# A change to a kernel

A Trainium2 kernel in raw Bass. Each change is traced through the code before it is run; then its result is given, and at the end why.

## The inputs

The reference program's inputs, by name, type and shape:

~~~text
x: float32 [32, 64, 256]
ctx_512: float32 [32, 64, 64]
L0_attn_conv_w: float32 [256, 1, 4]
L0_attn_conv_b: float32 [256]
L0_attn_x_proj_w: float32 [160, 256]
L0_attn_dt_proj_w: float32 [256, 128]
L0_attn_dt_proj_b: float32 [256]
L0_attn_A_log: float32 [256, 16]
L0_attn_D_param: float32 [256]
L0_xattn_Wq: float32 [2048, 256]
L0_xattn_w_kc_q: float32 [16, 128, 192]
L0_xattn_w_kc_kv: float32 [16, 128, 64]
L0_xattn_W_qr: float32 [16, 192, 64]
L0_xattn_W_kr: float32 [16, 64, 64]
L0_xattn_Wo: float32 [256, 2048]
L0_ffn_gate_w: float32 [8, 256]
L0_ffn_w1: float32 [8, 256, 176]
L0_ffn_w2: float32 [8, 176, 256]
L0_ffn_w3: float32 [8, 256, 176]
L0_ffn_sw1: float32 [256, 176]
L0_ffn_sw2: float32 [176, 256]
L0_ffn_sw3: float32 [256, 176]
~~~

## The kernel

This version passes the check below. Parts that the changes do not touch are left out, as marked.

~~~python
import numpy as np
import concourse.bass as bass
import concourse.mybir as mybir
from contextlib import ExitStack
P = 128
D = 256
KD = D // P
T_ALL, SEQ = 2048, 64
GT = 512
NG = T_ALL // GT
TT = GT // P
NB = GT // SEQ
NBP = NB // 2
NS, RANK, TAPS = 16, 128, 4
H, DC, DQ, R = 16, 64, 192, 64
HP = H // 2
QT = 2 * DQ // P
E, HID = 8, 176
MT = -(-((E + 1) * HID) // P)
RING, RING2 = 2, 3
WIDE = KD * QT * P
SLOT3 = 3
REGION = 18 * GT
LOG_FLOOR = 1e-38
EPS = 1e-5
UNITS = [0, 0, 0, 0, 1, 2, 2, 2, 1, 0, 1, 1, 1, 1, 0, 1, 1, 0, 1, 1, 0, 0]
TAIL_AT = (3, 6)
FRONT = [[], ["split", "abs"], ["log1p"], ["series"], ["dt"], [], [], []]
LOG_AT = 2
X3_EARLY = 1
assert len(UNITS) == HP + 1 + MT and sum(UNITS) == NS
def pool_adds(g):
    return FIRST_ADDS if isinstance(g, int) and g == 0 else POOL_ADDS
def states(step, ahead):
    first = sum(UNITS[:step])
    return range(first, first + UNITS[step]) if ahead else range(0)
LN_PARTS = (1, 1, 2)
def ln_var(k):
    return 2 * TT // LN_PARTS[k] + 2
def ln_out(k):
    return 3 * TT // LN_PARTS[k] + 6
CONV_N = KD * TAPS
SPLITS = HP + MT
SP_M, SP_DT, SP_N = 1, 12, 13
SMALL = 1 / 64
SPLIT_N = 4
UNIT_N = 4
TAIL_YT, TAIL_X1, TAIL_N = 2, 4, 4
KV_N = 5
PROD_N = 2 * QT
SM_MAX, SM_N = 1, 2
FOLD_Q = (3, 3, 3, 3, 2, 2)
FOLD_P = {9: 1, 10: 1, 11: 1, 12: 1, 13: 1, 14: 1, 15: 2}
assert sum(FOLD_Q) == H and sum(FOLD_P.values()) == HP
def heads_at(n):
    first = sum(FOLD_Q[:n])
    return range(first, first + sum(FOLD_Q[n:n + 1]))
def pairs_at(n):
    first = sum(k for at, k in FOLD_P.items() if at < n)
    return range(first, first + FOLD_P.get(n, 0))
SPLIT_AT = ((), (None, 0), (1, 2), (3, 4), (5, 6), (7, 8), (9, 10), (11, 12))
SLOTS = 3
ADD_LAG = 2
FIRST_ADDS = (1, 3, 5, 7, 9, 11, 13)
POOL_ADDS = (1, 2)
DOWN_LAG = 7
GATE_N = 29
FFN_N = 2
def before(g, per, s, depth):
    return g * per + max(0, s + 1 - depth)
CREDIT = {"sync": {"out_done": 16},
          "tensor": dict.fromkeys(["pe_hu", "pe_ctx", "pe_sc", "pe_w2", "pe_qp", "pe_at", "pe_comb",
                                   "pe_qb"], 1),
          "scalar": dict.fromkeys(["act_g", "act_hq", "act_b", "act_c"], 1),
          "gpsimd": dict.fromkeys(["pool_at", "pool_act", "pool_hc", "kv"], 1),
          "vector": dict.fromkeys(["x2_ready", "ffn", "unit", "tail", "y_add"], 1)}
CREDIT_OF = {name: c for names in CREDIT.values() for name, c in names.items()}
class Sems(dict):
    def at(self, name, n):
        return self[name], n + CREDIT_OF.get(name, 0)
class Steps:
    def __init__(self, eng, s, name, per):
        self.eng, self.s, self.name, self.per, self.k, self.base = eng, s, name, per, 0, 0
    def start(self, round_):
        assert self.k in (0, self.per), (self.k, self.per)
        self.base, self.k = round_ * self.per, 0
        return self
    def mark(self, instruction):
        self.k += 1
        instruction.then_inc(self.s[self.name], 1)
    def at(self, k):
        return self.s.at(self.name, self.base + k)
    def link(self, instruction):
        self.mark(instruction)
        self.eng.wait_ge(*self.at(self.k))
def build(nc, a, out):
    f32, f32r, bf16 = mybir.dt.float32, mybir.dt.float32r, mybir.dt.bfloat16
    ALU, ACT, AX = mybir.AluOpType, mybir.ActivationFunctionType, mybir.AxisListType
    ctx = ExitStack()
    with ctx:
        def sb(name, shape, dt=f32):
            return ctx.enter_context(nc.sbuf_tensor(name, shape, dt))
        def sem(name):
            return ctx.enter_context(nc.semaphore(name))
# ... lines 105 to 113 left out
        xp_dt = sb("xp_dt", [P, KD, RANK])
        xp_bc = sb("xp_bc", [P, KD, 96])
        dtw = sb("dtw", [RANK, D])
        gate_w = sb("gate_w", [P, KD, E])
        gate_hi, gate_lo = sb("gate_hi", [P, KD, E], f32r), sb("gate_lo", [P, KD, E], f32r)
        prio = sb("prio", [P, E])
        minus_half = sb("minus_half", [P, TT])
        n_mat = sb("n_mat", [P, HP, 2, 4, DC])
        u_mat = sb("u_mat", [P, HP, D])
        w2 = sb("w2", [P, RING2, D])
        w13 = sb("w13", [P, RING, 2, KD, P])
        w_hl = sb("w_hl", [P, SLOT3, 2, WIDE], f32r)
        w13_hl = sb("w13_hl", [P, RING, 2, 2 * KD * P], f32r)
        minus_id = sb("minus_id", [P, P], f32r)
        split_dram = nc.dram_tensor("w_split", (SPLITS, P, 2, WIDE), f32, kind="Internal").ap()
        x_raw = sb("x_raw", [P, TT, D])
        x1 = sb("x1", [P, TT, D])
        x2 = sb("x2", [P, TT, D])
        ln_stats = [sb(f"ln_stats{k}", [P, TT, 6]) for k in range(3)]
        ln_mv = [sb(f"ln_mv{k}", [P, TT, 2]) for k in range(3)]
        ln_s = [sb(f"ln_s{k}", [P, 3, TT]) for k in range(3)]
        conv_in = sb("conv_in", [P, KD, NB, SEQ + TAPS - 1])
        xc = sb("xc", [P, KD, GT])
        dt_ = sb("dt", [P, KD, GT])
        u = sb("u", [P, KD, GT])
        da = sb("da", [P, 2, KD, GT])
        v = sb("v", [P, KD, GT])
        h = sb("h", [P, SLOTS, KD, GT])
        y = sb("y", [P, KD, GT])
        b_sb = sb("b_sb", [P, 2, GT])
        c_sb = sb("c_sb", [P, 2, GT])
        bc_parts = sb("bc_parts", [96, GT], bf16)
        xn1 = v[:, :, :].rearrange("p k t -> p (k t)").rearrange("p (t d) -> p t d", t=TT)
        acc = v
        th_c = h[:, 1]
# ... lines 149 to 155 left out
        yt = v
        xn2 = h[:, 0].rearrange("p k t -> p (k t)").rearrange("p (t d) -> p t d", t=TT)
        x_hi, x_lo = sb("x_hi", [P, KD, GT], f32r), sb("x_lo", [P, KD, GT], f32r)
        kr = sb("kr", [P, NB, DC])
# ... lines 160 to 162 left out
        at = [0]
        def part(n, start=None):
            if start is not None:
                at[0] = start
            s = region[:, at[0]:at[0] + n]
            at[0] += n
            assert at[0] <= REGION, at[0]
            return s
# ... lines 171 to 185 left out
        th_f = part(2 * GT).rearrange("p (k n) -> p k n", k=2)
        xn3 = region[:, 0:TT * D].rearrange("p (t d) -> p t d", t=TT)
        gw = part(2 * GT).rearrange("p (k n) -> p k n", k=2)
        gt = [sb(f"gt{k}", [P, TT, E]) for k in range(7)]
        g_s = sb("g_s", [P, 8, TT])
        g_bf = sb("g_bf", [P, 2, TT, E], bf16)
        comb = sb("comb", [P, TT, 96])
        comb_t = sb("comb_t", [96, GT], bf16)
        bank = [ctx.enter_context(nc.psum_tensor(f"bank{i}", [P, GT], f32)) for i in range(8)]
        dtc_ps, bc_ps = bank[0], bank[1]
        q_ps, r2, r3 = [bank[3], bank[4], bank[5]], bank[6], bank[7]
        x3_ps = [bank[5], bank[6]]
        w2_ps = [bank[2], bank[6]]
        x1_ps = tail_ps = [bank[0], bank[1]]
        z_ps = [bank[2], bank[0]]
        def hu_ps(use):
            return bank[(3, 4, 5, 6, 2)[use]] if use < 5 else bank[3 + (use - 5) % 3]
        names = """ld_ident ld_const ld_mix ld_prep1 ld_prep2 ld_x ld_c ld_w13_0 ld_w13_1 ld_w2_0 ld_w2_1 ld_w2_2 out_done
            gate_split hq_lo x3_lo minus_ready
            fold_hi pe_fold fold_lo w13_hi pe_w13 w13_lo st_w_0 st_w_1 st_w_2 st_w13_0 st_w13_1 ld_w_0 ld_w_1 ld_w_2
            mem_set a_ready conv_scaled ln1 ln2 ln3 pow1 pow2 pow3
            pe_x1t act_conv_in conv act_tanh xc_ready pe_proj act_dt_raw act_bc_hi act_bc_part bc_split
            pe_z act_z softplus act_e act_ln pe_b pe_c act_c act_b act_da unit pool_hc y_add
            tail pe_yt pe_x2t act_hq
            kv pe_kv act_kb pe_qb prod_done pe_qp act_qp pe_sc softmax act_ex pool_at pe_at act_at pe_ctx
            act_ctx pe_wo x2_ready pe_x3t act_x3t pe_logit act_ge gate pe_comb act_comb pe_hu pe_g act_tf
            ffn act_g pool_act pe_w2 pe_prep1 pe_prep2 pe_prep3 prep2_out prep3_out""".split()
        s = Sems((n, sem(n)) for n in names)
        def split_of(n):
            slot = n % SLOT3
            if n < HP:
                return [w_hl[:, slot, i, :].rearrange("p (k c) -> p k c", k=KD) for i in range(2)]
            return [w_hl[:, slot, i, 0:2 * KD * P].rearrange("p (w k c) -> p w k c", w=2, k=KD) for i in range(2)]
        def fold_view(hd, i):
            view = split_of(hd // 2)[i]
            return view[:, :, (hd % 2) * DQ:(hd % 2 + 1) * DQ]
        def w_bytes(n):
            return WIDE if n < HP else 2 * KD * P
        def loads_of(g, n):
            slot = n % SLOT3
            return f"ld_w_{slot}", (g * len(range(slot, SPLITS, SLOT3)) + n // SLOT3 + 1) * 16
        block = ctx.enter_context(nc.Block())
        LN_SEM = [("ln1", "pow1"), ("ln2", "pow2"), ("ln3", "pow3")]
        @block.sync
        def _(sp):
            for name, c in CREDIT["sync"].items():
                sp.sem_inc(s[name], c)
            def load(name, dst, src):
                sp.dma_start(dst, src).then_inc(s[name], 16)
            def load_x(g):
                sp.wait_ge(*s.at("tail", g * TAIL_N))
                load("ld_x", x_raw[:, :, :], a["x"][bass.ds(g * GT, GT), :].rearrange("(n p) d -> p n d", p=P))
            def load_ctx(g):
                sp.wait_ge(*s.at("kv", g * KV_N))
                src = a["ctx"][bass.ds(g * GT, GT), :].rearrange("(b l) d -> l b d", l=SEQ)
                for dup in range(2):
                    load("ld_c", kr[dup * SEQ:(dup + 1) * SEQ, :, :], src)
            def load_w2(g, m):
                sp.wait_ge(*s.at("pe_w2", before(g, MT, m, RING2)))
                load(f"ld_w2_{m % RING2}", w2[:, m % RING2], a["w2"][m])
            def load_w13(m):
                if m >= RING:
                    sp.wait_ge(*s.at("pe_w13", m - RING + 1))
                load(f"ld_w13_{m % RING}", w13[:, m % RING], a["w13"][m])
            def keep_query(n):
                sp.wait_ge(*s.at("fold_lo", 2 * n + 2))
                sp.dma_start(split_dram[n, :, :, :],
                             w_hl[:, n % SLOT3, :, :].bitcast(f32)).then_inc(s[f"st_w_{n % SLOT3}"], 16)
            def keep_w13(m):
                sp.wait_ge(*s.at("w13_lo", m + 1))
                sp.dma_start(split_dram[HP + m, :, :, 0:2 * KD * P],
                             w13_hl[:, m % RING, :, :].bitcast(f32)).then_inc(s[f"st_w13_{m % RING}"], 16)
                if m + RING < MT:
                    load_w13(m + RING)
            def load_split(g, n, fresh=False):
                if n >= SLOT3 + HP:
                    sp.wait_ge(*s.at("pe_hu", g * MT + n - SLOT3 - HP + 1))
                elif n >= SLOT3:
                    sp.wait_ge(*s.at("pe_qb", (g * HP + n - SLOT3 + 1) * QT))
                elif not fresh:
                    sp.wait_ge(*s.at("pe_hu", g * MT - SLOT3 + n + 1))
                if g == 0 and n >= HP:
                    sp.wait_ge(*s.at(f"st_w13_{(n - HP) % RING}", 16 * ((n - HP) // RING + 1)))
                load(f"ld_w_{n % SLOT3}", w_hl[:, n % SLOT3, :, 0:w_bytes(n)].bitcast(f32),
                     split_dram[n, :, :, 0:w_bytes(n)])
            def stream(g, ahead):
                for p in range(HP):
                    if p + SLOT3 < HP:
                        load_split(g, p + SLOT3)
                    for m in SPLIT_AT[p] if g == 0 else ():
                        if m is not None:
                            keep_w13(m)
                for m in range(MT):
                    load_split(g, HP + m)
                    if m >= DOWN_LAG:
                        load_w2(g, m - DOWN_LAG)
                for m in range(MT - DOWN_LAG, MT):
                    load_w2(g, m)
                    if ahead and m == MT - DOWN_LAG + RING2 - 1:
                        for n in range(SLOT3):
                            load_split(g + 1, n)
            load_x(0)
            load("ld_ident", ident[:, :], a["ident"])
            load("ld_mix", conv_w[:, :, :], a["conv_w"])
            load("ld_mix", vecs[:, :, :], a["vecs"])
            load("ld_mix", a_neg[:, :, :], a["a_log"])
            load("ld_mix", xp_dt[:, :, :], a["xp_dt"])
            load("ld_mix", xp_bc[:, :, :], a["xp_bc"])
            load("ld_mix", dtw[:, :], a["dtw"])
            load("ld_mix", sel_bc[:, :, :], a["sel_bc"])
            load("ld_const", rope_k[:, :, :], a["rope_k"])
            load("ld_const", rope_q[:, :, :, :], a["rope_q"])
            load("ld_const", sel_comb[:, :, :], a["sel_comb"])
            load("ld_const", gate_w[:, :, :], a["gate_w"])
            load("ld_const", prio[:, :], a["prio"])
            load_ctx(0)
            load("ld_prep1", wq_in, a["wq"])
            load("ld_prep1", wkq_in, a["wkq"])
            for m in range(RING):
                load_w13(m)
            for n in range(HP):
                keep_query(n)
            sp.wait_ge(*s.at("pe_prep1", H))
            sp.wait_ge(*s.at("kv", KV_N))
            load("ld_prep2", wo_in, a["wo"])
            load("ld_prep2", wkv_in, a["wkv"])
            load("ld_prep2", wkr_in[0:R], a["wkr"])
            load("ld_prep2", wkr_in[R:2 * R], a["wkr"])
            load("ld_prep2", wqr_in, a["wqr"])
            for n in range(HP - SLOT3, HP):
                sp.wait_ge(*s.at(f"st_w_{n % SLOT3}", 16 * (n // SLOT3 + 1)))
            for n in range(SLOT3):
                load_split(0, n, fresh=True)
            load_x(1)
            def store(g):
                sp.wait_ge(*s.at("x2_ready", (g + 1) * 4))
                sp.dma_start(out[bass.ds(g * GT, GT), :].rearrange("(n p) d -> p n d", p=P),
                             x2[:, :, :]).then_inc(s["out_done"], 16)
            for g in range(NG):
                if g + 1 < NG:
                    load_ctx(g + 1)
                stream(g, g + 1 < NG)
                if g + 2 < NG:
                    load_x(g + 2)
                store(g)
            sp.wait_ge(*s.at("out_done", 16 * NG))
        @block.gpsimd
        def _(pool):
            for name, c in CREDIT["gpsimd"].items():
                pool.sem_inc(s[name], c)
            for k, (t, val) in enumerate([
                    (conv_in[:, :, :, 0:TAPS - 1], 0.0),
                    (minus_half[:, :], -0.5),
                    (bd[0:SEQ, :, SEQ:], 0.0), (bd[SEQ:, :, 0:SEQ], 0.0),
                    (da[:, :, :, 0:GT:SEQ], 0.0),
                    (n_mat[:, :, :, 1:3, :], 0.0),
                    (comb[:, :, :], 0.0)]):
                nc.gpsimd.memset(t, val).then_inc(s["mem_set"], 1)
                pool.wait_ge(*s.at("mem_set", k + 1))
            nc.gpsimd.memset(comb[:, :, E:E + 1], 0.5).then_inc(s["mem_set"], 1)
            pool.wait_ge(*s.at("mem_set", 8))
            def rstd(k, g):
                dve_sem, pool_sem = LN_SEM[k]
                for part_ in range(LN_PARTS[k]):
                    ts = slice(part_ * TT // LN_PARTS[k], (part_ + 1) * TT // LN_PARTS[k])
                    pool.wait_ge(*s.at(dve_sem, (g * LN_PARTS[k] + part_) * ln_out(k) + ln_var(k)))
                    nc.gpsimd.tensor_tensor(ln_s[k][:, 1, ts], ln_s[k][:, 0, ts], minus_half[:, ts],
                                            ALU.pow).then_inc(s[pool_sem], 1)
            kv = Steps(pool, s, "kv", KV_N)
            def rope_keys(g):
                kv.start(g)
                pool.wait_ge(*s.at("ld_c", (g + 1) * 32))
                pool.wait_ge(*s.at("pe_ctx", g * HP))
                cos = rope_k[:, 0:1, :].to_broadcast([P, NB, DC])
                for lo in (0, DC // 2):
                    hi = DC // 2 - lo
                    kv.mark(nc.gpsimd.tensor_tensor(
                        kr_t[:, :, lo:lo + DC // 2], kr[:, :, hi:hi + DC // 2],
                        rope_k[:, 1:2, lo:lo + DC // 2].to_broadcast([P, NB, DC // 2]), ALU.mult))
# ... lines 365 to 368 left out
            def unit(g, n):
# ... lines 370 to 377 left out
                if n == 0:
                    pool.wait_ge(*s.at("tail", g * TAIL_N))
                c = c_sb[:, n % 2:n % 2 + 1, :].to_broadcast([P, KD, GT])
                nc.gpsimd.tensor_tensor(h[:, n % SLOTS] if n else y[:, :, :], h[:, n % SLOTS], c,
                                        ALU.mult).then_inc(s["pool_hc"], 1)
            def norm(g, p):
                n = g * HP + p
                pool.wait_ge(*s.at("softmax", n * SM_N + SM_N))
                pool.wait_ge(*s.at("pe_at", n))
                inv = sm_s[:, 2, :].unsqueeze(2).to_broadcast([P, NB, SEQ])
                nc.gpsimd.tensor_tensor(sh, ex, inv, ALU.mult).then_inc(s["pool_at"], 1)
            def ffn_tile(g, m):
                n = g * MT + m
                pool.wait_ge(*s.at("ffn", (n + 1) * FFN_N))
                pool.wait_ge(*s.at("act_g", n + 1))
                nc.gpsimd.tensor_tensor(act_h[:, m, :], th_f[:, m % 2, :], gw[:, m % 2, :],
                                        ALU.mult).then_inc(s["pool_act"], 1)
            rstd(0, 0)
            pool.wait_ge(*s.at("ld_const", 80))
            rope_keys(0)
            for n in range(NS):
# ... lines 399 to 422 left out
        def _(act):
            for name, c in CREDIT["scalar"].items():
                act.sem_inc(s[name], c)
            def evict(dst, src, name):
                nc.scalar.activation(dst, src, ACT.Copy).then_inc(s[name], 1)
            act.wait_ge(*s.at("ld_mix", 7 * 16))
            nc.scalar.activation(a_neg[:, :, :], a_neg[:, :, :], ACT.Exp).then_inc(s["a_ready"], 1)
            def front_conv_in(g):
                act.wait_ge(*s.at("pe_x1t", g + 1))
                for k in range(KD):
                    evict(conv_in[:, k, :, TAPS - 1:], x1_ps[k][:, :].rearrange("p (b t) -> p b t", b=NB),
                          "act_conv_in")
            def front_tanh(g):
                act.wait_ge(*s.at("conv", (g + 1) * CONV_N))
                nc.scalar.activation(th_c, acc[:, :, :], ACT.Tanh).then_inc(s["act_tanh"], 1)
            def front_proj(g):
                act.wait_ge(*s.at("pe_proj", 2 * g + 1))
                evict(dt_raw, dtc_ps[:, :], "act_dt_raw")
                act.wait_ge(*s.at("pe_proj", 2 * g + 2))
                evict(bc_hi, bc_ps[0:96, :], "act_bc_hi")
                evict(bc_parts[0:32, :], bc_ps[0:32, :], "act_bc_part")
            def front_z(g):
                act.wait_ge(*s.at("pe_z", g + 1))
                for k in range(KD):
                    nc.scalar.activation(zs[:, k, :], z_ps[k][:, :], ACT.Identity,
                                         bias=dt_b[:, k:k + 1]).then_inc(s["act_z"], 1)
            def front_log(g):
                act.wait_ge(*s.at("softplus", g * SP_N + SP_M))
                nc.scalar.activation(sp_e[:, :, :], sp_e[:, :, :], ACT.Exp).then_inc(s["act_e"], 1)
                act.wait_ge(*s.at("act_e", g + 1))
                nc.scalar.activation(sp_ln[:, :, :], sp_e[:, :, :], ACT.Ln, bias=1.0).then_inc(s["act_ln"], 1)
            def decay(g, n):
                act.wait_ge(*s.at("unit", before(g, NS, n, 2) * UNIT_N))
                act.wait_ge(*s.at("softplus", g * SP_N + SP_DT))
                for k in range(KD):
                    dst = da[:, n % 2, k, :].rearrange("p (b t) -> p b t", b=NB)[:, :, 1:]
                    src = dt_[:, k, :].rearrange("p (b t) -> p b t", b=NB)[:, :, 1:]
                    nc.scalar.activation(dst, src, ACT.Exp, scale=a_neg[:, k, n:n + 1]).then_inc(s["act_da"], 1)
            def take_b(g, n):
                act.wait_ge(*s.at("pe_b", g * NS + n + 1))
                act.wait_ge(*s.at("unit", before(g, NS, n, 2) * UNIT_N))
                evict(b_sb[:, n % 2, :], bc_ps[:, :], "act_b")
            def take_c(g, n):
                act.wait_ge(*s.at("pe_c", g * NS + n + 1))
                act.wait_ge(*s.at("pool_hc", before(g, NS, n, 2)))
                evict(c_sb[:, n % 2, :], dtc_ps[:, :], "act_c")
            def fetch(g, n):
                take_b(g, n)
                decay(g, n)
                take_c(g, n)
            def tail_hq(g):
                act.wait_ge(*s.at("pe_x2t", g + 1))
                act.wait_ge(*s.at("pe_hu", g * MT))
                for k in range(KD):
                    evict(x_hi[:, k, :], tail_ps[k][:, :], "act_hq")
            def keys(g):
                act.wait_ge(*s.at("pe_kv", g + 1))
                act.wait_ge(*s.at("pe_sc", g * HP))
                for k, b in enumerate((q_ps[1], r3)):
                    evict(kb[:, 4 * k:4 * k + 4, :], b[:, :].rearrange("p (b c) -> p b c", c=P), "act_kb")
            def pair_qp(g, p):
                n = g * HP + p
                act.wait_ge(*s.at("pe_qp", n + 1))
                act.wait_ge(*s.at("pe_sc", n))
                evict(qp, r2[:, :], "act_qp")
            def pair_at(g, p):
                n = g * HP + p
                act.wait_ge(*s.at("pe_at", n + 1))
                act.wait_ge(*s.at("pe_ctx", n))
                evict(at_t, r3[:, :].rearrange("p (b s) -> p b s", b=NBP), "act_at")
            def pair_exp(g, p):
                n = g * HP + p
                act.wait_ge(*s.at("softmax", n * SM_N + SM_MAX))
                act.wait_ge(*s.at("pool_at", n))
                for b in range(NB):
                    nc.scalar.activation(ex[:, b, :], r2[:, b * SEQ:(b + 1) * SEQ], ACT.Exp,
                                         bias=sm_s[:, 0, b:b + 1],
                                         accum_out=sm_s[:, 1, b:b + 1]).then_inc(s["act_ex"], 1)
            def pair_ctx(g, p):
                n = g * HP + p
                act.wait_ge(*s.at("pe_ctx", n + 1))
                if p == 0:
                    act.wait_ge(*s.at("pe_w2", g * MT))
                evict(ctx_t[:, p, :], r3[:, :], "act_ctx")
            def ffn_tile(g, m):
                n = g * MT + m
                act.wait_ge(*s.at("pe_hu", n + 1))
                act.wait_ge(*s.at("pool_act", before(g, MT, m, 2)))
                nc.scalar.activation(th_f[:, m % 2, :], hu_ps(2 * m)[:, :], ACT.Tanh,
                                     scale=0.5).then_inc(s["act_tf"], 1)
            def ffn_gate(g, m):
                n = g * MT + m
                act.wait_ge(*s.at("pe_g", n + 1))
                act.wait_ge(*s.at("pool_act", before(g, MT, m, 2)))
                evict(gw[:, m % 2, :], r3[:, :], "act_g")
            act.wait_ge(*s.at("ld_ident", 16))
            nc.scalar.mul(minus_id[:, :], ident[:, :], -1.0).then_inc(s["minus_ready"], 1)
            act.wait_ge(*s.at("a_ready", 1))
# ... lines 521 to 527 left out
            def folded(hd):
                return bank[3 + hd % 4][:, 0:KD * DQ].rearrange("p (k c) -> p k c", k=KD)
            def fold_hi(hd):
                act.wait_ge(*s.at("pe_prep1", hd + 1))
                if hd // 2 >= SLOT3:
                    act.wait_ge(*s.at(f"st_w_{hd // 2 % SLOT3}", 16 * (hd // 2 // SLOT3)))
                evict(fold_view(hd, 1), folded(hd), "fold_hi")
            def fold_lo(hd):
                act.wait_ge(*s.at("pe_fold", hd + 1))
                evict(fold_view(hd, 0), folded(hd), "fold_lo")
            def w13_hi(m):
                act.wait_ge(*s.at(f"ld_w13_{m % RING}", (m // RING + 1) * 16))
                if m >= RING:
                    act.wait_ge(*s.at(f"st_w13_{m % RING}", 16 * (m // RING)))
                evict(w13_hl[:, m % RING, 1, :], w13[:, m % RING].rearrange("p w k c -> p (w k c)"), "w13_hi")
            def w13_lo(m):
                act.wait_ge(*s.at("pe_w13", m + 1))
                evict(w13_hl[:, m % RING, 0, :], bank[2][:, :], "w13_lo")
            def fold_pair(p):
                act.wait_ge(*s.at("pe_prep2", p + 1))
                for c in range(2):
                    src = bank[3 + 2 * c + p % 2][:, 0:4 * DC].rearrange("p (b d) -> p b d", b=4)
                    evict(n_mat[:, p, c, 0:4:3, :], src[:, 0:4:3, :], "prep2_out")
                    for b, rows in ((1, slice(0, SEQ)), (2, slice(SEQ, P))):
                        evict(n_mat[rows, p, c, b, :], src[rows, b, :], "prep2_out")
                act.wait_ge(*s.at("pe_prep3", p + 1))
                evict(u_mat[:, p, :], bank[7][:, 0:D], "prep3_out")
            act.wait_ge(*s.at("ld_const", 80))
            evict(gate_hi[:, :, :], gate_w[:, :, :], "gate_split")
            act.wait_ge(*s.at("mem_set", 8))
# ... lines 558 to 571 left out
            def body(g, ahead):
# ... lines 573 to 618 left out
                act.wait_ge(*s.at("pe_logit", g + 1))
                nc.scalar.activation(gt[0][:, :, :], r3[:, 0:TT * E].rearrange("p (t e) -> p t e", e=E),
                                     ACT.Exp, scale=-1.0).then_inc(s["act_ge"], 1)
                for m in range(MT):
# ... lines 623 to 636 left out
                if ahead:
                    tail_hq(g + 1)
                    keys(g + 1)
            for g in range(NG):
                body(g, g + 1 < NG)
        @block.vector
        def _(dve):
            for name, c in CREDIT["vector"].items():
                dve.sem_inc(s[name], c)
            V = nc.vector
            ln = [Steps(dve, s, LN_SEM[k][0], ln_out(k)) for k in range(3)]
            def layernorm(k, g, x, xn, part_=0, meanwhile=None):
                st, mv, w = ln_stats[k], ln_mv[k], ln_s[k]
                n = g * LN_PARTS[k] + part_
                tiles = range(part_ * TT // LN_PARTS[k], (part_ + 1) * TT // LN_PARTS[k])
                ts = slice(tiles[0], tiles[-1] + 1)
                step = ln[k].start(n)
                for t in tiles:
                    step.mark(V.bn_stats(st[:, t, :], x[:, t, :]))
                dve.wait_ge(*step.at(len(tiles)))
                step.mark(V.memset(w[:, 2, ts], 0.0))
                for t in tiles:
                    step.mark(V.bn_aggr(mv[:, t, :], st[:, t, :]))
                dve.wait_ge(*step.at(2 * len(tiles) + 1))
                step.mark(V.tensor_scalar(w[:, 0, ts], mv[:, ts, 1], EPS, None, ALU.add))
                if meanwhile:
                    meanwhile()
                dve.wait_ge(*s.at(LN_SEM[k][1], n + 1))
                step.link(V.tensor_tensor(w[:, 2, ts], w[:, 1, ts], w[:, 1, ts], ALU.mult))
                step.link(V.tensor_tensor(w[:, 2, ts], w[:, 2, ts], w[:, 0, ts], ALU.mult))
                step.link(V.tensor_scalar(w[:, 2, ts], w[:, 2, ts], -0.5, 1.5, ALU.mult, ALU.add))
                step.link(V.tensor_tensor(w[:, 1, ts], w[:, 2, ts], w[:, 1, ts], ALU.mult))
                for t in tiles:
                    step.mark(V.tensor_scalar(xn[:, t, :], x[:, t, :], mv[:, t, 0:1], w[:, 1, t:t + 1],
                                              ALU.subtract, ALU.mult))
            def front_ln(g, meanwhile=None):
                dve.wait_ge(*s.at("ld_x", (g + 1) * 16))
                layernorm(0, g, x_raw, xn1, meanwhile=meanwhile)
            conv = Steps(dve, s, "conv", CONV_N)
            def front_conv(g):
                conv.start(g)
                dve.wait_ge(*s.at("act_conv_in", (g + 1) * KD))
                for j in range(TAPS):
                    for k in range(KD):
                        o = acc[:, k, :].rearrange("p (b t) -> p b t", b=NB)
                        i_ = conv_in[:, k, :, j:j + SEQ]
                        if j:
                            dve.wait_ge(*conv.at(KD * (j - 1) + k + 1))
                            conv.mark(V.scalar_tensor_tensor(out=o, in0=i_, scalar=conv_w[:, k, j:j + 1], in1=o,
                                                             op0=ALU.mult, op1=ALU.add))
                        else:
                            conv.mark(V.tensor_scalar(o, i_, conv_w[:, k, 0:1], conv_b[:, k:k + 1],
                                                      ALU.mult, ALU.add))
            def front_silu(g):
                dve.wait_ge(*s.at("act_tanh", g + 1))
                V.scalar_tensor_tensor(out=xc[:, :, :], in0=th_c, scalar=1.0, in1=acc[:, :, :],
                                       op0=ALU.add, op1=ALU.mult).then_inc(s["xc_ready"], 1)
            split = Steps(dve, s, "bc_split", SPLIT_N)
            soft = Steps(dve, s, "softplus", SP_N)
            def front_split(g):
                split.start(g)
                dve.wait_ge(*s.at("act_bc_hi", g + 1))
                dve.wait_ge(*s.at("act_bc_part", g + 1))
                split.link(V.tensor_tensor(bc_r, bc_ps[0:96, :], bc_hi, ALU.subtract))
                split.mark(V.tensor_copy(bc_parts[32:64, :], bc_r[32:64, :]))
                split.link(V.tensor_copy(bc_hi[64:96], bc_r[64:96, :]))
                split.mark(V.tensor_tensor(bc_parts[64:96, :], bc_r[64:96, :], bc_hi[64:96], ALU.subtract))
            def front_abs(g):
                soft.start(g)
                dve.wait_ge(*s.at("act_z", (g + 1) * KD))
                soft.mark(V.scalar_tensor_tensor(out=sp_e[:, :, :], in0=zs, scalar=-1.0, in1=zs,
                                                 op0=ALU.mult, op1=ALU.min))
            def front_log1p(g):
                dve.wait_ge(*s.at("act_e", g + 1))
                soft.link(V.tensor_scalar(sp_c, sp_e[:, :, :], 1.0, -1.0, ALU.add, ALU.add))
                soft.link(V.tensor_tensor(sp_c, sp_e[:, :, :], sp_c, ALU.subtract))
                dve.wait_ge(*s.at("act_ln", g + 1))
                soft.link(V.tensor_tensor(sp_c, sp_ln[:, :, :], sp_c, ALU.add))
                e, series = sp_e[:, :, :], u[:, :, :]
                soft.link(V.tensor_scalar(series, e, -1 / 4, 1 / 3, ALU.mult, ALU.add))
                soft.link(V.tensor_tensor(series, series, e, ALU.mult))
            def front_series(g):
                e, series = sp_e[:, :, :], u[:, :, :]
                for c in (-1 / 2, 1.0):
                    soft.link(V.scalar_tensor_tensor(out=series, in0=series, scalar=c, in1=e,
                                                     op0=ALU.add, op1=ALU.mult))
                soft.mark(V.scalar_tensor_tensor(out=series, in0=e, scalar=SMALL, in1=series,
                                                 op0=ALU.is_lt, op1=ALU.mult))
            def front_dt(g):
                e, series = sp_e[:, :, :], u[:, :, :]
                soft.link(V.scalar_tensor_tensor(out=sp_c, in0=e, scalar=SMALL, in1=sp_c,
                                                 op0=ALU.is_ge, op1=ALU.mult))
                soft.link(V.tensor_tensor(sp_c, sp_c, series, ALU.add))
                soft.link(V.scalar_tensor_tensor(out=dt_[:, :, :], in0=zs, scalar=0.0, in1=sp_c,
                                                 op0=ALU.max, op1=ALU.add))
                soft.link(V.tensor_tensor(u[:, :, :], dt_[:, :, :], xc[:, :, :], ALU.mult))
            steps = Steps(dve, s, "unit", UNIT_N)
            def add_y(g, n):
                if n > 0 and n not in pool_adds(g):
                    dve.wait_ge(*s.at("pool_hc", g * NS + n + 1))
                    dve.wait_ge(*s.at("y_add", g * (NS - 1) + n - 1))
                    V.tensor_tensor(y[:, :, :], y[:, :, :], h[:, n % SLOTS], ALU.add).then_inc(s["y_add"], 1)
            def unit(g, n):
                steps.start(g * NS + n)
                dve.wait_ge(*s.at("act_b", g * NS + n + 1))
                b = b_sb[:, n % 2:n % 2 + 1, :].to_broadcast([P, KD, GT])
                steps.mark(V.tensor_tensor(v[:, :, :], u[:, :, :], b, ALU.mult))
                dve.wait_ge(*s.at("act_da", (g * NS + n + 1) * KD))
                d3 = da[:, n % 2].rearrange("p k (b t) -> p (k b) t", b=NB)[:, :, 1:]
                steps.mark(V.tensor_scalar(d3, d3, LOG_FLOOR, None, ALU.max))
                dve.wait_ge(*steps.at(1))
                steps.mark(V.tensor_scalar(v[:, :, :], v[:, :, :], LOG_FLOOR, None, ALU.max))
                add_y(g, n - ADD_LAG)
                dve.wait_ge(*steps.at(3))
# ... lines 751 to 753 left out
                steps.link(V.tensor_tensor_scan(h[:, n % SLOTS].rearrange("p k t -> p (k t)"),
                                                da[:, n % 2].rearrange("p k t -> p (k t)"),
                                                v[:, :, :].rearrange("p k t -> p (k t)"),
                                                0.0, ALU.mult, ALU.add))
            tail_s = Steps(dve, s, "tail", TAIL_N)
            def tail(g):
                tail_s.start(g)
                for n in range(NS - ADD_LAG, NS):
                    add_y(g, n)
                dve.wait_ge(*s.at("y_add", (g + 1) * (NS - 1)))
                for k in range(KD):
                    tail_s.mark(V.scalar_tensor_tensor(out=yt[:, k, :], in0=xc[:, k, :], scalar=d_par[:, k:k + 1],
                                                       in1=y[:, k, :], op0=ALU.mult, op1=ALU.add))
                dve.wait_ge(*s.at("pe_yt", g + 1))
                for j in range(2):
                    tail_s.mark(V.tensor_tensor(x1[:, 2 * j:2 * j + 2, :], x_raw[:, 2 * j:2 * j + 2, :],
                                                tail_ps[j][:, :].rearrange("p (t d) -> p t d", t=2), ALU.add))
                dve.wait_ge(*tail_s.at(TAIL_X1))
                layernorm(1, g, x1, xn2)
            def hq_lo(g):
                dve.wait_ge(*s.at("act_hq", (g + 1) * KD))
                for k in range(KD):
                    V.tensor_tensor(x_lo[:, k, :], tail_ps[k][:, :], x_hi[:, k, :].bitcast(f32),
                                    ALU.subtract).then_inc(s["hq_lo"], 1)
            def x3_lo(g, j):
                dve.wait_ge(*s.at("act_x3t", 2 * g + j + 1))
                cols = slice(j * GT // 2, (j + 1) * GT // 2)
                V.tensor_tensor(x_lo[:, :, cols], x3_ps[j][:, :].rearrange("p (k n) -> p k n", k=KD),
                                x_hi[:, :, cols].bitcast(f32), ALU.subtract).then_inc(s["x3_lo"], 1)
            def products(g, p):
                n = g * HP + p
                if p == 0:
                    dve.wait_ge(*s.at("pe_w2", g * MT))
                dve.wait_ge(*s.at("pe_qp", n))
                for t in range(QT):
                    dve.wait_ge(*s.at("pe_qb", n * QT + t + 1))
                    for c in range(2):
                        tab = rope_q[:, c, t, :].unsqueeze(1).to_broadcast([P, NB, SEQ])
                        V.tensor_tensor(prod[:, t, c, :].rearrange("p (b s) -> p b s", b=NB),
                                        q_ps[t][:, :].rearrange("p (b s) -> p b s", b=NB), tab,
                                        ALU.mult).then_inc(s["prod_done"], 1)
            sm = Steps(dve, s, "softmax", SM_N)
            def softmax_max(g, p):
                n = g * HP + p
                sm.start(n)
                dve.wait_ge(*s.at("pe_sc", n + 1))
                sc = r2[:, :].rearrange("p (g l) -> p g l", l=SEQ)
                sm.mark(V.tensor_reduce(sm_s[:, 0, :], sc, axis=AX.X, op=ALU.max, negate=True))
            def softmax_inv(g, p):
                n = g * HP + p
                dve.wait_ge(*s.at("act_ex", (n + 1) * NB))
                dve.wait_ge(*s.at("pool_at", n))
                sm.mark(V.reciprocal(sm_s[:, 2, :], sm_s[:, 1, :]))
            f = Steps(dve, s, "ffn", FFN_N)
            def ffn_tile(g, m):
                f.start(g * MT + m)
                dve.wait_ge(*s.at("act_tf", g * MT + m + 1))
                hb, ub = hu_ps(2 * m), hu_ps(2 * m + 1)
                th = th_f[:, m % 2, :]
                f.link(V.scalar_tensor_tensor(out=th, in0=th, scalar=1.0, in1=hb[:, :], op0=ALU.add, op1=ALU.mult))
                f.mark(V.tensor_tensor(th, th, ub[:, :], ALU.mult))
            gate = Steps(dve, s, "gate", GATE_N)
            def route(g):
                gate.start(g)
                tiny = lambda k: g_s[:, k, :]
                wide = lambda k: g_s[:, k, :].unsqueeze(2).to_broadcast([P, TT, E])
                pr = prio[:, :].unsqueeze(1).to_broadcast([P, TT, E])
                step, tt = gate.link, V.tensor_tensor
                dve.wait_ge(*s.at("act_ge", g + 1))
# ... lines 823 to 850 left out
            def route_parts(g):
                gate.mark(V.tensor_copy(comb[:, :, 32:32 + E], g_bf[:, 1]))
                gate.mark(V.tensor_tensor(comb[:, :, 64:64 + E], gt[1][:, :, :], g_bf[:, 1], ALU.subtract))
            front_ln(0)
            dve.wait_ge(*s.at("ld_mix", 7 * 16))
            V.tensor_scalar(conv_w[:, :, :], conv_w[:, :, :], 0.5, None, ALU.mult).then_inc(s["conv_scaled"], 1)
            V.tensor_scalar(conv_b, conv_b, 0.5, None, ALU.mult).then_inc(s["conv_scaled"], 1)
# ... lines 858 to 875 left out
            def body(g, ahead, further):
# ... lines 877 to 879 left out
                for p in range(HP):
# ... lines 881 to 888 left out
                    for n in states(p, ahead):
                        unit(g + 1, n)
                dve.wait_ge(*s.at("out_done", g * 16))
                for j in range(2):
                    dve.wait_ge(*s.at("pe_wo", 2 * g + j + 1))
# ... lines 894 to 922 left out
        def _(pe):
# ... lines 924 to 926 left out
            def group(b, pairs, name=None):
                for i_, (l, r) in enumerate(pairs):
                    last = mm(b, l, r, start=i_ == 0, stop=i_ == len(pairs) - 1)
                if name:
                    last.then_inc(s[name], 1)
            def passes(hi, lo, k, cols=slice(0, GT)):
                return [(hi, x_hi[:, k, cols]), (hi, x_lo[:, k, cols]), (lo, x_hi[:, k, cols])]
            def to_channels(xn, banks, name, tiles=range(TT)):
                for k in range(KD):
                    for t in tiles:
                        last = nc.tensor.transpose(banks[k][:, t * P:(t + 1) * P], xn[:, t, k * P:(k + 1) * P],
                                                   ident[:, :])
                last.then_inc(s[name], 1)
            def front_x1t(g, wait_lo):
                pe.wait_ge(*s.at("ln1", (g + 1) * ln_out(0)))
                pe.wait_ge(*s.at("act_hq", g * KD))
                if wait_lo:
                    pe.wait_ge(*s.at("hq_lo", g * KD))
                to_channels(xn1, x1_ps, "pe_x1t")
            def front_proj(g):
                pe.wait_ge(*s.at("xc_ready", g + 1))
                pe.wait_ge(*s.at("act_conv_in", (g + 1) * KD))
                pe.wait_ge(*s.at("act_c", g * NS))
                group(dtc_ps[:, :], [(xp_dt[:, k, :], xc[:, k, :]) for k in range(KD)], "pe_proj")
                group(bc_ps[0:96, :], [(xp_bc[:, k, :], xc[:, k, :]) for k in range(KD)], "pe_proj")
            def front_z(g):
                pe.wait_ge(*s.at("act_dt_raw", g + 1))
                for k in range(KD):
                    group(z_ps[k][:, :], [(dtw[:, k * P:(k + 1) * P], dt_raw)], "pe_z" if k == KD - 1 else None)
            def send_b(g, n):
                if n == 0:
                    pe.wait_ge(*s.at("bc_split", (g + 1) * SPLIT_N))
                pe.wait_ge(*s.at("act_b", g * NS + n))
                group(bc_ps[:, :], [(sel_bc[:, n, :], bc_parts[:, :])], "pe_b")
            def send_c(g, n):
                if n == 0:
                    pe.wait_ge(*s.at("act_z", (g + 1) * KD))
                pe.wait_ge(*s.at("act_c", g * NS + n))
                group(dtc_ps[:, :], [(sel_bc[:, NS + n, :], bc_parts[:, :])], "pe_c")
            def tail_yt(g):
                pe.wait_ge(*s.at("tail", g * TAIL_N + TAIL_YT))
                for t in range(TT):
                    for k in range(KD):
                        at_ = (t % 2) * D + k * P
                        last = nc.tensor.transpose(tail_ps[t // 2][:, at_:at_ + P], yt[:, k, t * P:(t + 1) * P],
                                                   ident[:, :])
                last.then_inc(s["pe_yt"], 1)
            def tail_x2t(g):
                pe.wait_ge(*s.at("ln2", (g + 1) * ln_out(1)))
                to_channels(xn2, tail_ps, "pe_x2t")
            def keys(g):
                pe.wait_ge(*s.at("kv", (g + 1) * KV_N))
                pe.wait_ge(*s.at("ffn", g * MT * FFN_N))
                pe.wait_ge(*s.at("act_g", g * MT))
                for b in range(NB):
                    last = nc.tensor.transpose((q_ps[1], r3)[b // 4][:, (b % 4) * P:(b % 4 + 1) * P], bd[:, b, :],
                                               ident[:, :])
                last.then_inc(s["pe_kv"], 1)
# ... lines 985 to 1012 left out
            def scores(g, p):
                n = g * HP + p
                pe.wait_ge(*s.at("act_qp", n + 1))
                if p == 0:
                    pe.wait_ge(*s.at("act_kb", (g + 1) * 2))
                for bp in range(NBP):
                    for o in range(2):
                        b = 2 * bp + o
                        last = mm(r2[o * SEQ:(o + 1) * SEQ, bp * P:(bp + 1) * P], qp[:, b * SEQ:(b + 1) * SEQ],
                                  kb[:, b, :], start=bp == 0, stop=bp == NBP - 1, skip_group_check=True)
                last.then_inc(s["pe_sc"], 1)
            def weights_t(g, p):
                n = g * HP + p
                pe.wait_ge(*s.at("pool_at", n + 1))
                if p:
                    pe.wait_ge(*s.at("act_ctx", n))
                w = sh.rearrange("p (b h) l -> p b (h l)", b=NBP)
                for bp in range(NBP):
                    last = nc.tensor.transpose(r3[:, bp * P:(bp + 1) * P], w[:, bp, :], ident[:, :])
                last.then_inc(s["pe_at"], 1)
            def context(g, p):
                n = g * HP + p
                pe.wait_ge(*s.at("act_at", n + 1))
                for b in range(NB):
                    last = mm(r3[:, b * SEQ:(b + 1) * SEQ], bd[:, b, :],
                              at_t[:, b // 2, (b % 2) * SEQ:(b % 2 + 1) * SEQ],
                              start=b == 0, stop=b == NB - 1, skip_group_check=True)
                last.then_inc(s["pe_ctx"], 1)
            def project(g, p, j):
                pe.wait_ge(*s.at("act_ctx", g * HP + p + 1))
                if p == 0:
                    pe.wait_ge(*s.at("prod_done", (g + 1) * HP * PROD_N))
                for t in (2 * j, 2 * j + 1):
                    last = mm(q_ps[j][:, (t % 2) * D:(t % 2 + 1) * D], ctx_t[:, p, t * P:(t + 1) * P],
                              u_mat[:, p, :], start=p == 0 and t % 2 == 0, stop=p == HP - 1,
                              skip_group_check=True)
                if p == HP - 1:
                    last.then_inc(s["pe_wo"], 1)
# ... lines 1051 to 1077 left out
            def x3_rows(g, j):
                pe.wait_ge(*s.at("ln3", (g * 2 + j + 1) * ln_out(2)))
                for k in range(KD):
                    for t in range(2):
                        at_ = (2 * k + t) * P
                        last = nc.tensor.transpose(x3_ps[j][:, at_:at_ + P], xn3[:, 2 * j + t, k * P:(k + 1) * P],
                                                   ident[:, :])
                last.then_inc(s["pe_x3t"], 1)
            def logits(g, j):
                pe.wait_ge(*s.at("x3_lo", 2 * g + j + 1))
                pe.wait_ge(*s.at("act_ctx", (g + 1) * HP))
                for t in (2 * j, 2 * j + 1):
                    pairs = [pair for k in range(KD)
                             for pair in passes(gate_hi[:, k, :], gate_lo[:, k, :], k, slice(t * P, (t + 1) * P))]
                    for i_, (w, x) in enumerate(pairs):
                        last = mm(r3[:, t * E:(t + 1) * E], x, w, start=(t, i_) == (0, 0),
                                  stop=(t, i_) == (TT - 1, len(pairs) - 1), skip_group_check=True)
                if j:
                    last.then_inc(s["pe_logit"], 1)
            def ffn_gate(g, m):
                n = g * MT + m
                if m:
                    pe.wait_ge(*s.at("act_g", n))
                else:
                    pe.wait_ge(*s.at("act_comb", g + 1))
                group(r3[:, :], [(sel_comb[:, m, :], comb_t[:, :])], "pe_g")
            def ffn_down(g, m, ahead):
                n = g * MT + m
                pe.wait_ge(*s.at("pool_act", n + 1))
                slot = m % RING2
                pe.wait_ge(*s.at(f"ld_w2_{slot}", (g * len(range(slot, MT, RING2)) + m // RING2 + 1) * 16))
                if m == 0:
                    pe.wait_ge(*s.at("ffn", (g * MT + 2) * FFN_N + 1))
                for t in range(TT):
                    last = mm(w2_ps[t // 2][:, (t % 2) * D:(t % 2 + 1) * D], act_h[:, m, t * P:(t + 1) * P],
                              w2[:, slot, :], start=m == 0 and t % 2 == 0, stop=m == MT - 1, skip_group_check=True)
                last.then_inc(s["pe_w2"], 1)
            pe.wait_ge(*s.at("ld_ident", 16))
            front_x1t(0, False)
            pe.wait_ge(*s.at("ld_const", 80))
            pe.wait_ge(*s.at("ld_mix", 7 * 16))
            front_proj(0)
            front_z(0)
            def fold_query(hd):
                if hd >= 4:
                    pe.wait_ge(*s.at("fold_lo", hd - 3))
                for k in range(KD):
                    last = mm(bank[3 + hd % 4][:, k * DQ:(k + 1) * DQ], wq_in[:, hd, k * P:(k + 1) * P],
                              wkq_in[:, hd, :], start=k == 0, stop=False, skip_group_check=True)
                last.then_inc(s["pe_prep1"], 1)
            def fold_rest(hd):
                pe.wait_ge(*s.at("fold_hi", hd + 1))
                mm(bank[3 + hd % 4][:, 0:KD * DQ].rearrange("p (k c) -> p k c", k=KD), minus_id[:, :],
                   fold_view(hd, 1), start=False, stop=True, skip_group_check=True).then_inc(s["pe_fold"], 1)
            def w13_whole(m):
                pe.wait_ge(*s.at(f"ld_w13_{m % RING}", (m // RING + 1) * 16))
                if m:
                    pe.wait_ge(*s.at("w13_lo", m))
                else:
                    pe.wait_ge(*s.at("act_z", 2 * KD))
                mm(bank[2][:, :], ident[:, :], w13[:, m % RING].rearrange("p w k c -> p (w k c)"), start=True,
                   stop=False)
            def w13_rest(m):
                pe.wait_ge(*s.at("w13_hi", m + 1))
                mm(bank[2][:, :], minus_id[:, :], w13_hl[:, m % RING, 1, :], start=False,
                   stop=True).then_inc(s["pe_w13"], 1)
# ... lines 1144 to 1162 left out
            send_c(0, 0)
            pe.wait_ge(*s.at("ld_prep1", 32))
            pe.wait_ge(*s.at("minus_ready", 1))
            for n in range(NS):
# ... lines 1167 to 1172 left out
                if 0 in pairs_at(n):
                    pe.wait_ge(*s.at("ld_prep2", 5 * 16))
                for p in pairs_at(n):
                    fold_pair(p)
# ... lines 1177 to 1274 left out
def rope_table(length, dim):
    inv = (1.0 / 10000.0 ** (np.arange(0, dim, 2, dtype=np.float32) / dim)).astype(np.float32)
    f = np.arange(length, dtype=np.float32)[:, None] * inv[None, :]
    return np.repeat(np.sin(f), 2, axis=-1), np.repeat(np.cos(f), 2, axis=-1)
def constants():
# ... lines 1280 to 1286 left out
    rope_k = np.tile(np.stack([cos_k, sin_k * sign], axis=1), (2, 1, 1))
# ... lines 1288 to 1295 left out
    return {"ident": np.eye(P, dtype=f32), "rope_q": rope_q.astype(f32), "rope_k": rope_k.astype(f32),
            "sel_bc": sel_bc.astype(np.dtype("bfloat16")),
            "sel_comb": sel_comb.reshape(96, MT, P).astype(np.dtype("bfloat16")),
            "prio": np.tile(np.arange(E, 0, -1, dtype=f32), (P, 1))}
# ... lines 1300 to 1304 left out
    def halves(w):
        return n(w).reshape(KD, P, -1).transpose(1, 0, 2)
# ... lines 1307 to 1309 left out
    def packed(w, sw):
        cols = np.concatenate([n(w).transpose(1, 0, 2).reshape(D, E * HID), n(sw),
                               np.zeros((D, pad), np.float32)], axis=1)
        return cols.reshape(KD, P, MT, P).transpose(2, 1, 0, 3)
# ... lines 1314 to 1329 left out
def kernel(**inputs):
    import concourse.bacc as bacc
    from concourse.bass_utils import run_bass_kernel_spmd
    arrays = {f"in_{k}": np.ascontiguousarray(v) for k, v in {**constants(), **laid_out(**inputs)}.items()}
    nc = bacc.Bacc("TRN2", target_bir_lowering=False, num_devices=1)
    aps = {k[3:]: nc.dram_tensor(k, v.shape, mybir.dt.from_np(v.dtype), kind="ExternalInput").ap()
           for k, v in arrays.items()}
    out = nc.dram_tensor("out", (T_ALL, D), mybir.dt.float32, kind="ExternalOutput").ap()
    build(nc, aps, out)
    r = run_bass_kernel_spmd(nc, [arrays], core_ids=[0])
    return r.results[0]["out"].reshape(T_ALL // SEQ, SEQ, D)
~~~

## The check

Each version is built for the chip and then run in the instruction-level simulator with its race detector on. The run must end, and the outputs must be finite and agree with the reference within bounds. A version can fail by a data race, a semaphore race, a deadlock, NaN or inf, wrong values, a read of memory that it has not written, or a refusal by the build. The simulator fills memory that was never written with NaN and refuses most reads of bytes that still belong to an earlier tile. The race detector takes semaphore waits and drains, with what follows from them, as order. Queue order serves between TensorE's matmuls and transposes, except in the row-tile case below; on another engine it does not order a compute instruction's write after an earlier compute instruction's read, whatever the distance. It also counts as data races, when nothing orders them, two engines on one PSUM bank and 32-partition quadrant, reads included; two matmuls from different row tiles of one tiling mode into one bank and quadrant; and two Pool instructions in which different Q7 cores both read or both write the same 16 partitions, the cores being counted from each operand's start partition. A wait on an engine's compute instruction covers its earlier compute instructions. Most reads of SBUF or PSUM bytes last written under another tensor's name are refused, padding included.

## Change 1, to the kernel above

~~~diff
--- before.py
+++ after.py
@@ -64,6 +64,7 @@
 FIRST_ADDS = (1, 3, 5, 7, 9, 11, 13)
 POOL_ADDS = (1, 2)
 DOWN_LAG = 7
+QUERY_AT = (8, 10, 12)
 GATE_N = 29
 FFN_N = 2
 def before(g, per, s, depth):
@@ -126,7 +127,7 @@
         w13_hl = sb("w13_hl", [P, RING, 2, 2 * KD * P], f32r)
         minus_id = sb("minus_id", [P, P], f32r)
         split_dram = nc.dram_tensor("w_split", (SPLITS, P, 2, WIDE), f32, kind="Internal").ap()
-        x_raw = sb("x_raw", [P, TT, D])
+        x_raws = [sb(f"x_raw{k}", [P, TT, D]) for k in range(2)]
         x1 = sb("x1", [P, TT, D])
         x2 = sb("x2", [P, TT, D])
         ln_stats = [sb(f"ln_stats{k}", [P, TT, 6]) for k in range(3)]
@@ -200,7 +201,7 @@
         z_ps = [bank[2], bank[0]]
         def hu_ps(use):
             return bank[(3, 4, 5, 6, 2)[use]] if use < 5 else bank[3 + (use - 5) % 3]
-        names = """ld_ident ld_const ld_mix ld_prep1 ld_prep2 ld_x ld_c ld_w13_0 ld_w13_1 ld_w2_0 ld_w2_1 ld_w2_2 out_done
+        names = """ld_ident ld_const ld_mix ld_prep1 ld_prep2 ld_x_0 ld_x_1 ld_c ld_w13_0 ld_w13_1 ld_w2_0 ld_w2_1 ld_w2_2 out_done
             gate_split hq_lo x3_lo minus_ready
             fold_hi pe_fold fold_lo w13_hi pe_w13 w13_lo st_w_0 st_w_1 st_w_2 st_w13_0 st_w13_1 ld_w_0 ld_w_1 ld_w_2
             mem_set a_ready conv_scaled ln1 ln2 ln3 pow1 pow2 pow3
@@ -233,8 +234,9 @@
             def load(name, dst, src):
                 sp.dma_start(dst, src).then_inc(s[name], 16)
             def load_x(g):
-                sp.wait_ge(*s.at("tail", g * TAIL_N))
-                load("ld_x", x_raw[:, :, :], a["x"][bass.ds(g * GT, GT), :].rearrange("(n p) d -> p n d", p=P))
+                if g >= 2:
+                    sp.wait_ge(*s.at("tail", (g - 1) * TAIL_N))
+                load(f"ld_x_{g % 2}", x_raws[g % 2][:, :, :], a["x"][bass.ds(g * GT, GT), :].rearrange("(n p) d -> p n d", p=P))
             def load_ctx(g):
                 sp.wait_ge(*s.at("kv", g * KV_N))
                 src = a["ctx"][bass.ds(g * GT, GT), :].rearrange("(b l) d -> l b d", l=SEQ)
@@ -281,9 +283,8 @@
                         load_w2(g, m - DOWN_LAG)
                 for m in range(MT - DOWN_LAG, MT):
                     load_w2(g, m)
-                    if ahead and m == MT - DOWN_LAG + RING2 - 1:
-                        for n in range(SLOT3):
-                            load_split(g + 1, n)
+                    if ahead and m in QUERY_AT:
+                        load_split(g + 1, QUERY_AT.index(m))
             load_x(0)
             load("ld_ident", ident[:, :], a["ident"])
             load("ld_mix", conv_w[:, :, :], a["conv_w"])
@@ -324,9 +325,9 @@
             for g in range(NG):
                 if g + 1 < NG:
                     load_ctx(g + 1)
-                stream(g, g + 1 < NG)
                 if g + 2 < NG:
                     load_x(g + 2)
+                stream(g, g + 1 < NG)
                 store(g)
             sp.wait_ge(*s.at("out_done", 16 * NG))
         @block.gpsimd
@@ -670,8 +671,8 @@
                     step.mark(V.tensor_scalar(xn[:, t, :], x[:, t, :], mv[:, t, 0:1], w[:, 1, t:t + 1],
                                               ALU.subtract, ALU.mult))
             def front_ln(g, meanwhile=None):
-                dve.wait_ge(*s.at("ld_x", (g + 1) * 16))
-                layernorm(0, g, x_raw, xn1, meanwhile=meanwhile)
+                dve.wait_ge(*s.at(f"ld_x_{g % 2}", (g // 2 + 1) * 16))
+                layernorm(0, g, x_raws[g % 2], xn1, meanwhile=meanwhile)
             conv = Steps(dve, s, "conv", CONV_N)
             def front_conv(g):
                 conv.start(g)
@@ -766,7 +767,7 @@
                                                        in1=y[:, k, :], op0=ALU.mult, op1=ALU.add))
                 dve.wait_ge(*s.at("pe_yt", g + 1))
                 for j in range(2):
-                    tail_s.mark(V.tensor_tensor(x1[:, 2 * j:2 * j + 2, :], x_raw[:, 2 * j:2 * j + 2, :],
+                    tail_s.mark(V.tensor_tensor(x1[:, 2 * j:2 * j + 2, :], x_raws[g % 2][:, 2 * j:2 * j + 2, :],
                                                 tail_ps[j][:, :].rearrange("p (t d) -> p t d", t=2), ALU.add))
                 dve.wait_ge(*tail_s.at(TAIL_X1))
                 layernorm(1, g, x1, xn2)
~~~

### Trace

1. Diff, hunk by hunk.
 - `QUERY_AT = (8, 10, 12)` is a new constant.
 - `x_raw` becomes `x_raws[0..1]`, each [128, 4, 256] f32, so 4096 B per partition are added.
 - Semaphore `ld_x` becomes `ld_x_0` and `ld_x_1`.
 - `load_x(g)` waits on `tail` only for g >= 2, at (g-1)*4, and fills buffer g % 2.
 - `stream` spreads the three `load_split(g + 1, n)` over m = 8, 10, 12. Slots 0, 1, 2 of `w_hl` and `ld_w_*` are touched.
 - In the SP loop, `load_x(g + 2)` moves in front of `stream(g)`.
 - `front_ln` waits `ld_x_{g % 2}` at (g // 2 + 1)*16 and reads `x_raws[g % 2]`.
 - `tail` reads `x_raws[g % 2]`.

2. Load counts. Group 0 brings `ld_x_0` to 16 and group 2 to 32. Group 1 brings `ld_x_1` to 16 and group 3 to 32. `front_ln(0..3)` waits 16, 16, 32, 32 on sems 0, 1, 0, 1. `CREDIT` names no `ld_x`, so no credit shifts these numbers. Each buffer is written in full under its own name before its `front_ln` reads it.

3. Does load 2 overwrite buffer 0 too early, or mix its increments with load 0's? `load_x(2)` waits `tail` at 1*4 (+1 credit), which is `tail(0)` with both x1 adds done, the last readers of buffer 0. `tail_s.mark` sits on those adds, and the wait covers the earlier `bn_stats` and `tensor_scalar` reads. `load_x(3)` waits `tail` at 8, which is `tail(1)`. Since `front_ln(0)` precedes `tail(0)` on VectorE, its wait for 16 is over before the next increments. The Trainium skill's warning about two DMAs in flight on one semaphore is met: each sem has one at a time.

4. `load_x(0)` and `load_x(1)` lose their wait. Each writes a fresh buffer, and the old wait of `load_x(0)` was only the credit. The old wait of `load_x(1)` on `tail(0)` also held back what SP issues next, so those DMAs need a look. `load_ctx(1)` overwrites `kr`. Its own line `sp.wait_ge(*s.at("kv", g * KV_N))` at 5 covers `rope_keys(0)`, and SP already waited for that before `ld_prep2`. `load_x(2)` then waits `tail(0)`, so `stream(0)` still starts after `tail(0)`, as before.

5. Did the old `ld_x` chain order anything on VectorE? `front_ln(1)` used to run only after `tail(0)`, through SP. In the old program it had to follow `tail(0)` in queue order, or the kernel would have hung. `xn1` and `yt` both lie on `v`. Can `xn1` of group 1 overwrite `yt` under the transposes? `tail` has `dve.wait_ge(*s.at("pe_yt", g + 1))` before its adds, so the reads are complete.
 Queue order does not order a VectorE write after an earlier read, so the scratch tensors need waits. `ln_stats0`: its old readers, the `bn_aggr`, were waited for by `step.at(2 * len(tiles) + 1)`. `ln_mv0` and `ln_s0`: `bn_aggr` and `memset` of the new round come after `dve.wait_ge(*step.at(len(tiles)))`, which covers every earlier VectorE instruction, the old `tensor_scalar` reads among them. Pool writes `ln_s0[:, 1]` only after the `ln_var` count, later still. The chain is not missed.

6. Deadlock from moving `load_x(g + 2)`? At g = 0 the wait is `tail(0)`; the old `load_x(1)` waited for the same value before `stream(0)`. At g = 1 the wait is `tail(1)`. The old SP waited for `tail(1)` in its `load_x(2)`, after `stream(0)` and before `store(0)`, so `tail(1)` needs nothing SP issues later. At g = 2 and g = 3 there is no load. The cycle does not exist.

7. `QUERY_AT`. MT = ceil(9*176/128) = 13, so the second loop runs m = 6..12 and reaches 8, 10 and 12. `QUERY_AT.index(m)` gives n = 0, 1, 2. Splits per slot: 0,3..18; 1,4..19; 2,5..20, seven each, so `loads_of` agrees.
 The waits are `pe_hu` at (g+1)*13 - 2, -1 and 0, after FFN tiles 10, 11 and 12, whose splits 18, 19 and 20 used slots 0, 1 and 2. No slot is overwritten while read, and each matmul's `ld_w` wait precedes the next increment.

8. Can the later issue of splits 1 and 2 hang TensorE? Split 1 now sits behind `load_w2(10)`, which needs `pe_w2` at g*13 + 8. Split 2 sits behind `load_w2(12)`, needing g*13 + 10. A hang would need the query of pair 1 to stand ahead of `ffn_down(7..9)`. `query` is left out. Its output is `q_ps`, read by `products`, and `products` of pair 0 has `dve.wait_ge(*s.at("pe_w2", g * MT))`, so all 13 down-projections precede the release of `q_ps`. Pair 1 therefore comes after `ffn_down(12)`. Pair 0 could come earlier, but its split is still issued right after `load_w2(8)`, as before.
 In the other direction, `load_w2(9)` and `load_w2(10)` now wait for `pe_hu` 11 instead of 13, and `load_w2(11)` and `load_w2(12)` for 12. So no `w2` load comes behind a stronger wait. Their slot waits `before(g, 13, m, 3)` are unchanged.

9. Last iteration: `ahead` is false at g = 3, so no split of group 4 is loaded. `store(g)` keeps `x2_ready` and `out_done`.

10. Space. The printed `sb` tensors come to about 143 KB. With 36,864 B for `region` and roughly 20 KB estimated for the constants and `bd` in left-out lines, the total is near 200 KB. 4096 B more gives about 204 KB against the roughly 208 KiB that the Trainium skill's SBUF page leaves usable. The left-out lines make this an estimate; it leaves room. The names list grows by one semaphore. Operands are SBUF f32 of the old shape, legal for the same instructions. A residual use of `x_raw` or `ld_x` in left-out lines cannot be checked; every printed use is renamed.

11. Weighing. No fault was found on any path. The riskiest new access is the DMA of group 2 or 3 into a buffer that `tail` reads, closed by `sp.wait_ge(*s.at("tail", (g - 1) * TAIL_N))`. The next is the delayed split loads, closed by the `pe_w2` wait in `products`. The forecast is that the version passes.

Verdict before the run: it passes the check (chance of passing: 91 in 100).

### Result

The version passed the check. It also gave the right result on a Trainium2 chip.

## Why change 1 passed

A near version failed with a semaphore race:

~~~text
SemaphoreRace: DVE (I-3238) waits for semaphore $105 ld_x >= 32, which can be met by SP (I-103) (incremented it to 32) and also by SP (I-108) (incremented it to 48): on hardware the wait may pass after either.
~~~

From that version to this one:

~~~diff
--- before.py
+++ after.py
@@ -202,5 +202,5 @@
         def hu_ps(use):
             return bank[(3, 4, 5, 6, 2)[use]] if use < 5 else bank[3 + (use - 5) % 3]
-        names = """ld_ident ld_const ld_mix ld_prep1 ld_prep2 ld_x ld_c ld_w13_0 ld_w13_1 ld_w2_0 ld_w2_1 ld_w2_2 out_done
+        names = """ld_ident ld_const ld_mix ld_prep1 ld_prep2 ld_x_0 ld_x_1 ld_c ld_w13_0 ld_w13_1 ld_w2_0 ld_w2_1 ld_w2_2 out_done
             gate_split hq_lo x3_lo minus_ready
             fold_hi pe_fold fold_lo w13_hi pe_w13 w13_lo st_w_0 st_w_1 st_w_2 st_w13_0 st_w13_1 ld_w_0 ld_w_1 ld_w_2
@@ -237,5 +237,5 @@
                 if g >= 2:
                     sp.wait_ge(*s.at("tail", (g - 1) * TAIL_N))
-                load("ld_x", x_raws[g % 2][:, :, :], a["x"][bass.ds(g * GT, GT), :].rearrange("(n p) d -> p n d", p=P))
+                load(f"ld_x_{g % 2}", x_raws[g % 2][:, :, :], a["x"][bass.ds(g * GT, GT), :].rearrange("(n p) d -> p n d", p=P))
             def load_ctx(g):
                 sp.wait_ge(*s.at("kv", g * KV_N))
@@ -672,5 +672,5 @@
                                               ALU.subtract, ALU.mult))
             def front_ln(g, meanwhile=None):
-                dve.wait_ge(*s.at("ld_x", (g + 1) * 16))
+                dve.wait_ge(*s.at(f"ld_x_{g % 2}", (g // 2 + 1) * 16))
                 layernorm(0, g, x_raws[g % 2], xn1, meanwhile=meanwhile)
             conv = Steps(dve, s, "conv", CONV_N)
~~~

The easiest place to break was the completion count of the x loads. With two buffers, `load_x(2)` waits only for `tail(0)` (`sp.wait_ge(*s.at("tail", (g - 1) * TAIL_N))`), while group 1's load may still be uncounted by VectorE, whose `front_ln(1)` comes after `tail(0)`.

On one `ld_x`, `front_ln(1)` waits for 32. Load 1 brings the count to 32 and load 2 to 48, with nothing ordering load 2 behind that wait or behind load 1's completion. This is the message's pair, I-103 and I-108.

The line that prevents it is `load(f"ld_x_{g % 2}", ...)`, matched by `dve.wait_ge(*s.at(f"ld_x_{g % 2}", (g // 2 + 1) * 16))`. Loads 0 and 2 count to 16 and 32 on one semaphore, loads 1 and 3 on the other. Load 2 follows `tail(0)`, and `front_ln(0)` has already passed its wait for 16 by then; load 3 stands likewise behind `tail(1)` and `front_ln(1)`.

The same `tail` wait protects the bytes, since its last marks are the x1 adds that read `x_raws[g % 2]`.

The rule is in the message (a wait that either increment can meet) and in the Trainium skill's DMA page: one semaphore per in-flight slot, since two DMAs sharing one can fill each other's count.

The trace in hindsight. Step 3 decided it: it placed the `front_ln(0)` wait before `tail(0)` and load 2 after it, and found one DMA at a time on each semaphore. That is exactly what the near version lacked. Step 8 rested on the left-out `query` for the place of pair 1 after `ffn_down(12)`; the clean run settles the doubt about a hang from the spread split loads. Step 10 estimated the constants and `bd`; its printed sum of about 143 KB recounts to 143,168 B, and the build settles the space. Step 10's open question about left-out uses of `x_raw` or `ld_x` is settled too, since the kernel built and ran.

To carry over. When a load becomes double-buffered and is issued earlier, check for each wait on its completion semaphore that the next load counted there is ordered behind that wait or behind the completion of the loads that the wait counts; freeing the buffer in time does not show this if both slots share one semaphore.
